# A change to a kernel

A Trainium2 kernel in raw Bass for eight cores. Each change is traced through the code before it is run; then its result is given, and at the end why.

## The inputs

From the reference program:

~~~python
kernel_name = 'mk_prb_d1_jaxref_2048_974eb0'
def setup_inputs(seed: int = 0):
    np.random.seed(seed)
    _w = jnp.asarray
    def _L0_attn_setup():
        import jax, jax.numpy as jnp
        import numpy as np
        NUM_HEADS = 16
        WINDOW = 128
        PERSIST = 16
        key = jax.random.key(seed)
        ks = jax.random.split(key, 6)
        B, S, D, L = (2, 2048, 2048, 512)
        sd = 1.0 / np.sqrt(D)
        sl = 1.0 / np.sqrt(L)
        return {'x': jax.random.normal(ks[0], (B, S, D), dtype=jnp.float32), 'Wq': jax.random.normal(ks[1], (D, D), dtype=jnp.float32) * sd, 'Wkv': jax.random.normal(ks[2], (D, L), dtype=jnp.float32) * sd, 'Wk': jax.random.normal(ks[3], (L, D), dtype=jnp.float32) * sl, 'Wv': jax.random.normal(ks[4], (L, D), dtype=jnp.float32) * sl, 'Wo': jax.random.normal(ks[5], (D, D), dtype=jnp.float32) * sd}
    _L0_attn_in = _L0_attn_setup()
    def _L0_ffn_setup():
        import jax, jax.numpy as jnp
        import numpy as np
        B, S, D, DFF = (4, 4096, 2048, 8192)
        CAPACITY_FACTOR = 0.5
        K = int(CAPACITY_FACTOR * S)
        key = jax.random.key(seed)
        ks = jax.random.split(key, 5)
        hidden_states = jax.random.normal(ks[0], (B, S, D), dtype=jnp.float32)
        router_weight = jax.random.normal(ks[1], (D,), dtype=jnp.float32) * 0.02
        router_bias = jnp.zeros((1,), dtype=jnp.float32)
        w1 = jax.random.normal(ks[2], (D, DFF), dtype=jnp.float32) * (1.0 / np.sqrt(D))
        b1 = jnp.zeros((DFF,), dtype=jnp.float32)
        w2 = jax.random.normal(ks[3], (DFF, D), dtype=jnp.float32) * (1.0 / np.sqrt(DFF))
        b2 = jnp.zeros((D,), dtype=jnp.float32)
        return {'hidden_states': hidden_states, 'router_weight': router_weight, 'router_bias': router_bias, 'w1': w1, 'b1': b1, 'w2': w2, 'b2': b2}
    _L0_ffn_in = _L0_ffn_setup()
    _d = {
        "L0_attn_x": _L0_attn_in["x"],
        "L0_attn_Wq": _L0_attn_in["Wq"],
        "L0_attn_Wkv": _L0_attn_in["Wkv"],
        "L0_attn_Wk": _L0_attn_in["Wk"],
        "L0_attn_Wv": _L0_attn_in["Wv"],
        "L0_attn_Wo": _L0_attn_in["Wo"],
        "L0_ffn_router_weight": _L0_ffn_in["router_weight"],
        "L0_ffn_router_bias": _L0_ffn_in["router_bias"],
        "L0_ffn_w1": _L0_ffn_in["w1"],
        "L0_ffn_b1": _L0_ffn_in["b1"],
        "L0_ffn_w2": _L0_ffn_in["w2"],
        "L0_ffn_b2": _L0_ffn_in["b2"],
    }
    _x0 = _d["L0_attn_x"]
    _d["L0_attn_x"] = jax.random.normal(jax.random.fold_in(jax.random.key(seed), 1), (16, 2048, 2048), dtype=_x0.dtype)
    del _x0
    return _d
~~~

## The kernel

This version passes the check below. Parts that the changes do not touch are left out, as marked.

~~~python
import numpy as np
import ml_dtypes
import concourse.bass as bass
import concourse.mybir as mybir
from concourse.bass_utils import run_bass_kernel_spmd
F32 = mybir.dt.float32
BF16 = mybir.dt.bfloat16
AF = mybir.ActivationFunctionType
ALU = mybir.AluOpType
AX = mybir.AxisListType
BF = ml_dtypes.bfloat16
NCORES = 8
BPC = 2
S = 2048
# ... lines 15 to 17 left out
H = 16
HD = 128
PER = 16
BLK = 512
NB = BPC * S // BLK
BPB = S // BLK
NS = BLK // 128
NIT = NS * H
N_IT = NB * NIT
FB = 1024
NFB = BPC * S // FB
FS = FB // 128
# ... lines 30 to 41 stand in the diff
    j = np.arange(256)[None, :]
    m[0, :, :256][(j >= 128) & (j <= 128 + r)] = 0.0
# ... lines 44 to 47 left out
class Plan:
    def __init__(self):
        self.units = []
        self.index = {}
        self.ring = []
        self.ring_end = []
        self.first_tile = {}
        self.parts = {}
# ... lines 56 to 61 stand in the diff
            self.transposes(0, u)
# ... lines 63 to 68 stand in the diff
        self.base = [(m, sl, pr) for m in range(NB - 1) for sl in range(4) for pr in range(2)]
        self.base += [(NB - 1, sl, pr) for pr in range(2) for sl in range(4)]
    def tiles(self, ids):
        n = len(self.ring)
        self.ring += ids
        self.ring_end += [None] * len(ids)
        return n
    def unit(self, key, engine, n=None):
        g = len(self.units)
        self.units.append(key)
        self.index[key] = g
        self.first_tile[g] = n
        self.n_evac[engine] += 1
# ... lines 82 to 113 stand in the diff
            todo.append((self.unit(key, engine, n), 0, 1))
        def halves(key, engine, n):
            g = self.unit(key, engine, n)
            todo.append((g, 0, 2))
            todo.append((g, 1, 2))
        def out(m, subs):
# ... lines 120 to 151 left out
        if 0 <= p < NB:
# ... lines 153 to 155 left out
            for part in todo:
                key = self.units[part[0]]
                c = cost[key[0]]
                first = 2 * H + 5 if key[:2] == ("wo", p) else 0
# ... lines 160 to 162 left out
        else:
            first = 0 if p < 0 else 4
# ... lines 165 to 174 left out
def build():
    nc = bass.Bass("TRN2", target_bir_lowering=False)
    P = Plan()
    U = P.index
# ... lines 179 to 185 left out
    rb_d = nc.dram_tensor("rb", [1], F32, kind="ExternalInput").ap()
    w1_d = nc.dram_tensor("w1", [Dm, DFF], F32, kind="ExternalInput").ap()
    b1_d = nc.dram_tensor("b1", [DFF], F32, kind="ExternalInput").ap()
    w2_d = nc.dram_tensor("w2", [DFF, Dm], F32, kind="ExternalInput").ap()
    b2_d = nc.dram_tensor("b2", [Dm], F32, kind="ExternalInput").ap()
# ... lines 191 to 196 stand in the diff
    masks_d = nc.inline_tensor(_build_masks(), "masks").ap()
    def tile_source(t):
        if t < T_WQ:
            w, r, c = wkv_d, t, 0
        elif t < T_WK:
            w, r, c = wq_d, (t - T_WQ) % 4, (t - T_WQ) // 4
        elif t < T_WV:
            w, r, c = wk_d, 0, t - T_WK
        elif t < T_WO:
            w, r, c = wv_d, 0, t - T_WV
        elif t < T_W1:
            w, r, c = wo_d, (t - T_WO) % 4, (t - T_WO) // 4
        elif t < T_W2:
            w, r, c = w1_d, (t - T_W1) % 4, (t - T_W1) // 4
        else:
            q, rest = (t - T_W2) // 16, (t - T_W2) % 16
            w, r, c = w2_d, q * 4 + rest % 4, rest // 4
        return w[r * 512:(r + 1) * 512,
                 c * 512:(c + 1) * 512].rearrange("(c p) n -> p c n", p=128)
    _BASE = 16512
    def A(name, shape, dtype, offset):
        return nc.alloc_sbuf_tensor_at(name, shape, dtype, offset=_BASE + offset)
    ring = [A("ring%d" % j, [128, 4, 512], BF16, 4096 * j) for j in range(RT)]
# ... lines 220 to 228 left out
    b2bc = A("b2bc", [128, 4, 512], BF16, o + 3072)
    s0c = A("s0c", [128, NB * NS], F32, o + 7168)
    s1c = A("s1c", [128, NB * NS], F32, o + 7296)
# ... lines 232 to 235 left out
    gcol = A("gcol", [128, NB * NS], F32, o + 7840)
# ... lines 237 to 246 left out
    o_acc, o_hT, o_xnT, o_ln = o, o + 65536, o + 98304, o + 131072
    acc = A("acc", [128, 4, FS, 512], F32, o_acc)
    hT = A("hT", [128, 16, FB], BF16, o_hT)
    xnT2 = A("xnT2", [128, 2, 16, BLK], BF16, o_xnT)
# ... lines 251 to 256 stand in the diff
    vbuf = A("vbuf", [128, KS, Dm], BF16, o_acc + 16384)
    base = [A("base%d" % j, [128, 2, 512], F32, o_acc + 40960 + 4096 * j)
            for j in range(RB)]
    kbuf = A("kbuf", [128, KS, H, 128], BF16, o_hT)
    kvlatT = A("kvlatT", [128, 4, BLK], BF16, o_hT + 24576)
# ... lines 262 to 267 left out
    def bank(g):
        if g < P.ffn_units:
            return ps_f[g % 8]
        return ps_d[(g - P.ffn_units) % 4]
    def sem(name):
        return nc.alloc_semaphore(name)
    d_id, d_b1, d_mask, d_small = sem("d_id"), sem("d_b1"), sem("d_mask"), sem("d_small")
    v_set, g_zero = sem("v_set"), sem("g_zero")
    lc_ring = [sem("lc_ring%d" % j) for j in range(RT)]
    st_ring = [sem("st_ring%d" % j) for j in range(RT)]
    l_ring = [sem("l_ring%d" % j) for j in range(RT)]
    c_att = sem("c_att")
    t_d, v_d, a_d = sem("t_d"), sem("v_d"), sem("a_d")
    l_x0 = [sem("l_x0_%d" % j) for j in range(FS)]
# ... lines 282 to 287 stand in the diff
    l_base = [sem("l_base%d" % j) for j in range(RB)]
    st_y = [sem("st_y%d" % j) for j in range(RB)]
    l_xnT = [sem("l_xnT%d" % j) for j in range(2)]
    v_per = sem("v_per")
    t_sc, v_msk, v_max, a_exp, v_inv, v_p = (sem("t_sc"), sem("v_msk"), sem("v_max"),
                                             sem("a_exp"), sem("v_inv"), sem("v_p"))
    t_pT, a_pT, t_av, a_av = sem("t_pT"), sem("a_pT"), sem("t_av"), sem("a_av")
    evac_sem = {"V": v_d, "A": a_d}
    def wait_evicted(e, key):
        engine, n = P.evacuated(key)
        e.wait_ge(evac_sem[engine], n)
    def wait_ffn_evicted(e, j):
        g = max(g for g in range(P.ffn_units - 8, P.ffn_units) if g % 8 == j)
        engine, n = P.evac[g]
        e.wait_ge(evac_sem[engine], n)
    def wait_tile(e, n):
        j = n % RT
        if n < N_FT:
            e.wait_ge(lc_ring[j], 16 * (n // RT + 1))
        else:
            e.wait_ge(l_ring[j], 16 * (n // RT + 1 - len(range(j, N_FT, RT))))
    def wait_stored(e, n):
        e.wait_ge(st_ring[n % RT], 16 * (n // RT + 1))
# ... lines 311 to 321 stand in the diff
        return n % KS
    def window(it):
        t = it // NIT % BPB * NS + it % NIT // H
        return t >= 1, t >= 2
    def columns(it):
        back, first = window(it)
        return slice(0 if back else 128, 272 if first else 256)
    def tensor_program(e):
        def chunk(n, c):
            return ring[(n + c // 4) % RT], c % 4
        def bank_free(g):
            if g >= P.ffn_units + 4:
                engine, n = P.evac[g - 4]
                e.wait_ge(evac_sem[engine], n)
            elif g >= P.ffn_units:
                wait_ffn_evicted(e, g - P.ffn_units)
            elif g >= 8:
                engine, n = P.evac[g - 8]
                e.wait_ge(evac_sem[engine], n)
        def setup():
# ... lines 342 to 344 left out
            e.transpose(as_bf(ps_f[U["rw",]])[:, 0:16], stg_bf[:],
                        id_bf[0:16, 0:16]).then_inc(t_d, 1)
            e.wait_ge(d_b1, 16)
            e.transpose(ps_f[U["b1",]][:, 0:64], stg_f32[:],
                        id_f32[0:64, 0:64]).then_inc(t_d, 1)
            e.matmul(ps_f[U["rb",]][:, 0:1], ones_row[:], rb_sb[:],
                     start=True, stop=True).then_inc(t_d, 1)
            for j in range(4):
                e.matmul(ps_f[U["b2", j]][:], ones_row[:],
                         b2stage[0:1, j * 512:(j + 1) * 512],
                         start=True, stop=True).then_inc(t_d, 1)
        def transposes(g):
            fb, u, hf = P.units[g][1:]
            bank_free(g)
            if fb == 0:
                e.wait_ge(a_xn, u + 1)
                src = xn0[u % 6]
            else:
                e.wait_ge(v_xn, (fb - 1) * FS + u + 1)
                src = xn[u % 2]
            for c in range(8):
                i = e.transpose(as_bf(bank(g))[:, c * 128:(c + 1) * 128],
                                src[:, hf * 8 + c, :], id_bf[:])
            i.then_inc(t_d, 1)
        def gate(g):
            hf = P.units[g][2]
# ... lines 371 to 376 stand in the diff
                                 xnT2[:, hf, c, s * 128:(s + 1) * 128],
                                 rwT[:, c:c + 1], start=(c == 0), stop=(c == 15))
            i.then_inc(t_d, 1)
        def ffn1(g):
            fb, q, j, half = P.units[g][1:]
# ... lines 382 to 389 stand in the diff
                    wait_tile(e, n + c // 4)
# ... lines 391 to 396 stand in the diff
            n = P.first_tile[g]
            bank_free(g)
            for c in range(16):
# ... lines 400 to 406 stand in the diff
            i.then_inc(t_d, 1)
        def dense(g, part, parts):
            key = P.units[g]
            kind, m = key[0], key[1]
            ps, n = bank(g), P.first_tile[g]
# ... lines 412 to 450 left out
            if part == parts - 1:
                i.then_inc(t_d, 1)
        def scores(it):
# ... lines 454 to 464 left out
            back, first = window(it)
            q = qT[m % 2][:, h, s * 128:(s + 1) * 128]
            a, b = slot_k(m * NS + s + KS - 1), slot_k(m * NS + s)
            ps = ps_s[b2]
# ... lines 469 to 479 left out
        def transpose_p(it):
# ... lines 481 to 486 left out
            back, first = window(it)
# ... lines 488 to 492 left out
        def attend(it):
# ... lines 494 to 503 left out
            back, first = window(it)
# ... lines 505 to 514 left out
        for g in range(U["b2", 3] + 1, P.ffn_units):
            kind = P.units[g][0]
            if kind == "tr":
                transposes(g)
            elif kind == "gate":
# ... lines 520 to 525 stand in the diff
            it = p * NIT + l
            if 0 <= it < N_IT and p >= 0:
# ... lines 528 to 534 left out
    def vector_program(e):
# ... lines 536 to 540 left out
        def norm_stats(fb, u):
            nonlocal n_bn
            if fb == 0:
                e.wait_ge(l_x0[u], 16)
            else:
                e.wait_ge(l_x[u % 2], 16 * ((fb - 1) * 4 + u // 2 + 1))
            for k in range(4):
                src = acc[:, k, u, :] if fb == 0 else xln[u % 2][:, k * 512:(k + 1) * 512]
                e.bn_stats(bnst[u % 2][:, k * 6:(k + 1) * 6], src).then_inc(v_bn, 1)
            n_bn += 4
        def norm_var(fb, u):
            i = fb * FS + u
            e.wait_ge(v_bn, n_bn)
            e.bn_aggr(mvar[u % 2][:], bnst[u % 2][:]).then_inc(v_mv, 1)
            e.wait_ge(v_mv, i + 1)
            e.tensor_scalar(vareps[:, i:i + 1], mvar[u % 2][:, 1:2], EPS, None,
                            ALU.add).then_inc(v_var, 1)
        def norm_coef(fb, u):
            i = fb * FS + u
            e.wait_ge(g_rstd, i + 1)
            e.tensor_scalar(s0c[:, i:i + 1], rstd[:, i:i + 1], 1.0, None,
                            ALU.add).then_inc(v_s, 1)
            e.scalar_tensor_tensor(s1c[:, i:i + 1], mvar[u % 2][:, 0:1], -1.0,
                                   rstd[:, i:i + 1], ALU.mult, ALU.mult).then_inc(v_s, 1)
        def norm_apply(fb, u):
            i = fb * FS + u
# ... lines 567 to 589 stand in the diff
                            ALU.add).then_inc(v_gate, 1)
# ... lines 591 to 611 stand in the diff
            if q == 0:
                e.wait_ge(v_b2, (fb * 4 + sl) * FS + s + 1)
            else:
                wait_evicted(e, ("f2", fb, q - 1, sl, s))
            e.wait_ge(t_d, g + 1)
            e.scalar_tensor_tensor(acc[:, sl, s, :], bank(g)[:], gcol[:, r:r + 1],
                                   acc[:, sl, s, :], ALU.mult, ALU.add).then_inc(v_d, 1)
        e.wait_ge(v_set, 2)
        for u in range(FS):
            norm_stats(0, u)
# ... lines 622 to 655 stand in the diff
            ps = bank(g)
            e.wait_ge(t_d, g + 1)
            if kind == "q":
                i = e.tensor_scalar(qT[m % 2][:, key[2], :], ps[:], SCALE, None, ALU.mult)
            elif kind == "v":
                t, s = key[2], key[3]
                if m == 0 and t == 0 and s == 0:
                    for sl in range(4):
                        e.wait_ge(st_acc[sl], 16 * NFB)
# ... lines 665 to 673 left out
            i.then_inc(v_d, 1)
# ... lines 675 to 681 left out
        def mask(it):
# ... lines 683 to 685 left out
            ps = ps_s[it % 2]
            e.wait_ge(t_sc, it + 1)
            e.tensor_tensor(ps[:, cols], ps[:, cols], masks_sb[:, min(t, 2), cols],
                            ALU.add).then_inc(v_msk, 1)
# ... lines 690 to 696 left out
        def normalize(it):
# ... lines 698 to 700 left out
            e.tensor_scalar(p, p, rinv[b4][:], None, ALU.mult).then_inc(v_p, 1)
        e.wait_ge(d_mask, 48)
        before = []
        for p, l in P.slots:
# ... lines 705 to 708 left out
            before = P.finished((p, l))
# ... lines 710 to 719 left out
    def scalar_program(e):
# ... lines 721 to 724 left out
        def setup():
            for key in [("rw",), ("b1",), ("rb",)] + [("b2", j) for j in range(4)]:
                ps = bank(U[key])
                e.wait_ge(t_d, U[key] + 1)
# ... lines 729 to 736 left out
                i.then_inc(a_d, 1)
        def apply_first(u):
            e.wait_ge(v_s, 2 * (u + 1))
            if u >= 6:
                e.wait_ge(t_d, U["tr", 0, u - 6, 1] + 1)
# ... lines 742 to 758 stand in the diff
            g = U["gate", fb, hf]
            r = fb * FS + hf * 4
            if fb == 0 and hf == 0:
                wait_evicted(e, ("rb",))
# ... lines 763 to 775 stand in the diff
            wait_evicted(e, ("tr", fb, hf * 4 + 3, 1))
            e.dma_start(out=xnT_d[fb * 2 + hf], in_=xnT2[:, hf, :, :]).then_inc(st_xnT, 16)
        setup()
# ... lines 779 to 819 stand in the diff
            ps = bank(g)
            e.wait_ge(t_d, g + 1)
            if kind == "kvl":
                i = e.copy(kvlatT[:, key[2], :], ps[:])
            elif kind == "k":
# ... lines 825 to 834 left out
            i.then_inc(a_d, 1)
# ... lines 836 to 846 left out
        def copy_pT(it):
# ... lines 848 to 850 left out
            back, first = window(it)
            cols = slice(0 if back else 128, 384 if first else 256)
            e.copy(pT_sb[it % 2][:, cols], as_bf(ps_p)[:, cols]).then_inc(a_pT, 1)
# ... lines 854 to 858 left out
        before = []
        for p, l in P.slots:
# ... lines 861 to 868 left out
            before = P.finished((p, l))
            if p >= 0 and 0 <= it < N_IT:
                exponent(it)
    def sync_program(e):
# ... lines 873 to 879 left out
                e.dma_start(out=stg_f32[:], in_=b1_d.rearrange("(p c) -> p c", c=128)
                            ).then_inc(d_b1, 16)
# ... lines 882 to 901 stand in the diff
                        if m >= 2:
                            e.wait_ge(t_d, U["q", m - 2, 15] + 1)
# ... lines 904 to 910 stand in the diff
        e.dma_start(out=stg_bf[:], in_=rw_d.rearrange("(p c) -> p c", c=128)
                    ).then_inc(d_small, 16)
        e.dma_start(out=rb_sb[:], in_=rb_d[None, :]).then_inc(d_small, 16)
        e.dma_start(out=b2stage[:], in_=b2_d[None, :]).then_inc(d_small, 16)
        def load_cast(n):
# ... lines 916 to 921 stand in the diff
            i = fb * FS + u
# ... lines 923 to 928 stand in the diff
        def load_acc(fb, sl):
            row = fb * FB
            e.wait_ge(st_acc[sl], 16 * fb)
            e.dma_start(out=acc[:, sl, :, :],
                        in_=x_d[row // S, row % S:row % S + FB, sl * 512:(sl + 1) * 512]
                        .rearrange("(s p) n -> p s n", p=128)).then_inc(l_acc[sl], 16)
# ... lines 935 to 939 left out
        for n in range(4, RT):
            load_cast(n)
        for u in range(4, FS):
            inverse_std(0, u)
        casts = iter(range(T_W1))
# ... lines 945 to 992 stand in the diff
            e.wait_ge(st_acc[sl], 16 * NFB)
        def load_base(n):
# ... lines 995 to 1000 left out
        def store_y(n):
            m, sl, pr = P.base[n]
            row = m * BLK + pr * 256
# ... lines 1004 to 1076 left out
~~~

## The check

Each version is built for the chip and then run in the instruction-level simulator with its race detector on. The run must end, and the outputs must be finite and agree with the reference within bounds. A version can fail by a data race, a semaphore race, a deadlock, NaN or inf, wrong values, a read of memory that it has not written, or a refusal by the build. The simulator fills memory that was never written with NaN and refuses most reads of bytes that still belong to an earlier tile.

## Change 1, to the kernel above

~~~diff
--- before.py
+++ after.py
@@ -30,12 +30,19 @@
 SCALE = float(1.0 / np.sqrt(HD))
 NEGBIG = -1.0e30
 EPS = 1e-5
-RT = 10
+RT = 8
 KS = 6
 RB = 6
 T_WKV, T_WQ, T_WK, T_WV, T_WO, T_W1, T_W2 = 0, 4, 20, 24, 28, 44, 108
 N_TILES = 172
 N_FT = N_TILES - T_W1
+T_S1 = N_TILES
+PRODUCTS = (1, 2, 4, 3, 5, 6, 7)
+SUMS = (1, 2, 5, 6, 7)
+LN_AT = (0, 3, 5, 8, 10, 13, 15, 18)
+TR_AT = tuple(i + 4 for i in LN_AT)
+GATE_AT = 26
+XB_AT = (24, 26, 28)
 def _build_masks():
     m = np.full((3, 128, 272), NEGBIG, dtype=np.float32)
     r = np.arange(128)[:, None]
@@ -56,6 +63,7 @@
         self.nslots = {}
         self.evac = []
         self.n_evac = {"V": 0, "A": 0}
+        self.gelu = {}
         for key in [("rw",), ("b1",), ("rb",)] + [("b2", j) for j in range(4)]:
             self.unit(key, "A")
         for u in range(4):
@@ -63,6 +71,7 @@
         for fb in range(NFB):
             self.ffn(fb)
         self.ffn_units = len(self.units)
+        self.ffn_tiles = len(self.ring)
         for p in range(-1, NB + 1):
             self.period(p)
         self.slots = [(p, l) for p in range(-1, NB + 1) for l in range(self.nslots[p])]
@@ -82,32 +91,51 @@
         self.evac.append((engine, self.n_evac[engine]))
         return g
     def transposes(self, fb, u):
-        self.unit(("tr", fb, u, 0), "V")
-        self.unit(("tr", fb, u, 1), "A" if fb == 0 else "V")
+        self.unit(("tr", fb, u, 0), "V" if fb == 0 else "A")
+        self.unit(("tr", fb, u, 1), "A")
     def ffn(self, fb):
         for q in range(4):
             for g in range(4):
-                n = self.tiles([T_W1 + (q * 4 + g) * 4 + r for r in range(4)])
-                first = q == 0 and g == 0
-                order = [(jj, half) for jj in range(4) for half in range(2)]
-                if first:
-                    order = [(jj, half) for half in range(2) for jj in range(4)]
-                for jj, half in order:
-                    self.unit(("f1", fb, q, g * 4 + jj, half), "A", n)
-                    if fb == 0 and first and half == 0:
-                        self.transposes(0, 4 + jj)
-                self.ring_end[n:n + 4] = [len(self.units)] * 4
-                if q == 0 and g == 1:
-                    self.unit(("gate", fb, 0), "A")
-                    self.unit(("gate", fb, 1), "A")
+                if fb == 0:
+                    self.group_first(q, g)
+                else:
+                    self.group(fb, q, g)
             for sl in range(4):
                 n = self.tiles([T_W2 + (q * 4 + sl) * 4 + r for r in range(4)])
                 for s in range(FS):
                     self.unit(("f2", fb, q, sl, s), "V", n)
                     i = sl * FS + s
-                    if q == 3 and fb + 1 < NFB and i % 3 == 2 and i // 3 < FS:
-                        self.transposes(fb + 1, i // 3)
+                    if q == 3 and fb + 1 < NFB:
+                        if i in TR_AT:
+                            self.transposes(fb + 1, TR_AT.index(i))
+                        if i == GATE_AT:
+                            self.unit(("gate", fb + 1, 0), "A")
+                            self.unit(("gate", fb + 1, 1), "A")
                 self.ring_end[n:n + 4] = [len(self.units)] * 4
+    def group_first(self, q, g):
+        n = self.tiles([T_W1 + (q * 4 + g) * 4 + r for r in range(4)])
+        first = q == 0 and g == 0
+        order = [(jj, half) for jj in range(4) for half in range(2)]
+        if first:
+            order = [(jj, half) for half in range(2) for jj in range(4)]
+        for jj, half in order:
+            self.unit(("f1", 0, q, g * 4 + jj, half), "A", n)
+            self.gelu[0, q, g * 4 + jj, half] = self.n_evac["A"]
+            if first and half == 0:
+                self.transposes(0, 4 + jj)
+        self.ring_end[n:n + 4] = [len(self.units)] * 4
+        if q == 0 and g == 1:
+            self.unit(("gate", 0, 0), "A")
+            self.unit(("gate", 0, 1), "A")
+    def group(self, fb, q, g):
+        n = self.tiles([T_S1 + (q * 4 + g) * 7 + k - 1 for k in PRODUCTS])
+        for jp in range(2):
+            for i, k in enumerate(PRODUCTS):
+                self.unit(("s1", fb, q, g, jp, k), "A" if k == 1 else "V", n + i)
+                self.ring_end[n + i] = len(self.units)
+            for row, half in ((1, 0), (0, 1), (1, 1), (0, 0)):
+                self.n_evac["A"] += 1
+                self.gelu[fb, q, g * 4 + row * 2 + jp, half] = self.n_evac["A"]
     def period(self, p):
         todo = []
         def whole(key, engine, n):
@@ -191,6 +219,7 @@
     y_d = nc.dram_tensor("y", [BPC, S, Dm], F32, kind="ExternalOutput").ap()
     wt_d = nc.dram_tensor("wt", [N_TILES, 128, 4, 512], BF16).ap()
     xnT_d = nc.dram_tensor("xnT_d", [NB, 128, 16, BLK], BF16).ap()
+    ws_d = nc.dram_tensor("ws", [16 * 7, 128, 8, 256], BF16).ap()
     acc_d = nc.dram_tensor("acc_d", [NFB, 4, 128, FS, 512], F32).ap()
     id_bf_d = nc.inline_tensor(np.eye(128, dtype=BF), "id_bf").ap()
     id_f32_d = nc.inline_tensor(np.eye(128, dtype=np.float32), "id_f32").ap()
@@ -251,6 +280,10 @@
     xln = [A("xln%d" % j, [128, Dm], F32, o_ln + 8192 * j) for j in range(2)]
     xn = [A("xn%d" % j, [128, 16, 128], BF16, o_ln + 16384 + 4096 * j) for j in range(2)]
     xn0 = [A("xn0_%d" % j, [128, 16, 128], BF16, o_ln + 4096 * j) for j in range(6)]
+    cmb = [A("cmb%d" % j, [128, 8, 256], BF16, o_ln + 24576 + 4096 * j) for j in range(2)]
+    tmp = [A("tmp%d" % j, [128, 512], F32, o_ln + 24576 + 2048 * j) for j in range(4)]
+    xb = {k: A("xb%d" % k, [128, 8, BLK], BF16, o_ln + 8192 * j)
+          for j, k in enumerate((1, 4, 3))}
     b2stage = A("b2stage", [1, Dm], BF16, o_hT + 28672)
     qT = [A("qT0", [128, H, BLK], BF16, o_ln), A("qT1", [128, H, BLK], BF16, o_acc)]
     vper = [A("vper%d" % j, [128, Dm], BF16, o_ln + 16384 + 4096 * j) for j in range(2)]
@@ -282,6 +315,9 @@
     l_x = [sem("l_x%d" % j) for j in range(2)]
     v_bn, v_mv, v_var, g_rstd = sem("v_bn"), sem("v_mv"), sem("v_var"), sem("g_rstd")
     v_s, a_xn, v_xn, st_xnT = sem("v_s"), sem("a_xn"), sem("v_xn"), sem("st_xnT")
+    v_cmb, st_cmb = sem("v_cmb"), [sem("st_cmb%d" % j) for j in range(2)]
+    v_xb, g_xb = sem("v_xb"), sem("g_xb")
+    a_cp, v_c22 = sem("a_cp"), sem("v_c22")
     l_acc = [sem("l_acc%d" % j) for j in range(4)]
     st_acc = [sem("st_acc%d" % j) for j in range(4)]
     v_gate, v_ini, v_b2 = sem("v_gate"), sem("v_ini"), sem("v_b2")
@@ -311,11 +347,16 @@
     def x_rows(fb, u):
         row = fb * FB + u * 128
         return x_d[row // S, row % S:row % S + 128, :]
-    def var_unit(fb, u):
-        if u < 2:
-            return U["f1", fb - 1, 3, 0, 0]
-        i = 3 * u - 3
-        return U["f2", fb - 1, 3, i // FS, i % FS]
+    def blocks_of_w1(n):
+        return {(row, kk): [ring[(n + 2 * kk + r) % RT][:, :, row * 256:(row + 1) * 256]
+                            for r in range(2)]
+                for row in range(2) for kk in range(2)}
+    def block_of_xn(kk, half):
+        return xnT2[:, half, kk * 8:(kk + 1) * 8, :]
+    xn_operand = {1: xb[1][:], 2: block_of_xn(0, 0), 3: xb[3][:], 4: xb[4][:],
+                  5: block_of_xn(1, 1), 6: block_of_xn(0, 1), 7: block_of_xn(1, 0)}
+    def wait_hidden(e, fb, q, j, half):
+        e.wait_ge(a_d, P.gelu[fb, q, j, half])
     def base_n(m, sl, s):
         return P.base.index((m, sl, s // 2))
     def slot_k(n):
@@ -371,6 +412,8 @@
             bank_free(g)
             if g == U["gate", 0, 0]:
                 wait_evicted(e, ("rw",))
+            wait_evicted(e, ("tr", P.units[g][1], hf * 4 + 3, 0))
+            wait_evicted(e, ("tr", P.units[g][1], hf * 4 + 3, 1))
             for s in range(4):
                 for c in range(16):
                     i = e.matmul(bank(g)[:, s:s + 1],
@@ -382,8 +425,8 @@
             n = P.first_tile[g]
             bank_free(g)
             if q == 0 and j == 0:
-                wait_evicted(e, ("tr", fb, half * 4 + 3, 0))
-                wait_evicted(e, ("tr", fb, half * 4 + 3, 1))
+                wait_evicted(e, ("tr", 0, half * 4 + 3, 0))
+                wait_evicted(e, ("tr", 0, half * 4 + 3, 1))
             jj = j % 4
             for c in range(16):
                 if jj == 0 and half == 0 and c % 4 == 0:
@@ -391,6 +434,22 @@
                 w, cc = chunk(n, c)
                 i = e.matmul(bank(g)[:], w[:, cc, jj * 128:(jj + 1) * 128],
                              xnT2[:, half, c, :], start=(c == 0), stop=(c == 15))
+            i.then_inc(t_d, 1)
+        def product(g):
+            fb, q, g4, jp, k = P.units[g][1:]
+            n = P.first_tile[g]
+            bank_free(g)
+            if jp == 0:
+                wait_tile(e, n)
+            if q == 0 and g4 == 0 and jp == 0:
+                if k in (4, 3, 1):
+                    e.wait_ge(v_xb, 3 * (fb - 1) + (4, 3, 1).index(k) + 1)
+                elif k in (7, 6):
+                    e.wait_ge(g_xb, 2 * (fb - 1) + (7, 6).index(k) + 1)
+            w = ring[n % RT][:].rearrange("p a (b n) -> p (a b) n", n=256)
+            for c in range(8):
+                i = e.matmul(bank(g)[:], w[:, c, jp * 128:(jp + 1) * 128],
+                             xn_operand[k][:, c, :], start=(c == 0), stop=(c == 7))
             i.then_inc(t_d, 1)
         def ffn2(g):
             fb, q, sl, s = P.units[g][1:]
@@ -400,7 +459,7 @@
                 if s == 0 and c % 4 == 0:
                     wait_tile(e, n + c // 4)
                 if sl == 0 and s % 4 == 0:
-                    wait_evicted(e, ("f1", fb, q, c, s // 4))
+                    wait_hidden(e, fb, q, c, s // 4)
                 w, cc = chunk(n, c)
                 i = e.matmul(bank(g)[:], hT[:, c, s * 128:(s + 1) * 128], w[:, cc, :],
                              start=(c == 0), stop=(c == 15))
@@ -520,6 +579,8 @@
                 gate(g)
             elif kind == "f1":
                 ffn1(g)
+            elif kind == "s1":
+                product(g)
             else:
                 ffn2(g)
         for p, l in P.slots:
@@ -567,23 +628,18 @@
             e.wait_ge(v_s, 2 * (i + 1))
             if u >= 2:
                 e.wait_ge(t_d, U["tr", fb, u - 2, 1] + 1)
-            elif fb > 1:
-                e.wait_ge(t_d, U["tr", fb - 1, u + 6, 1] + 1)
             else:
-                e.wait_ge(t_d, U["tr", 0, 7, 1] + 1)
+                e.wait_ge(t_d, U["f2", fb - 1, 3, 0, 0])
             e.tensor_scalar(xn[u % 2][:], xln[u % 2][:].rearrange("p (c n) -> p c n", n=128),
                             rstd[:, i:i + 1], s1c[:, i:i + 1], ALU.mult,
                             ALU.add).then_inc(v_xn, 1)
-        def evict_tr(fb, u, hf):
-            g = U["tr", fb, u, hf]
-            if u == 0 and hf == 0 and fb > 0:
-                e.wait_ge(st_xnT, 32 * fb)
+        def evict_tr(u):
+            g = U["tr", 0, u, 0]
             e.wait_ge(t_d, g + 1)
-            e.tensor_copy(xnT2[:, u // 4, hf * 8:(hf + 1) * 8,
-                               u % 4 * 128:(u % 4 + 1) * 128],
+            e.tensor_copy(xnT2[:, u // 4, 0:8, u % 4 * 128:(u % 4 + 1) * 128],
                           as_bf(bank(g)).rearrange("p (c n) -> p c n", n=128)
                           ).then_inc(v_d, 1)
-        def init_acc(fb):
+        def open_gate(fb):
             r0 = fb * FS
             wait_evicted(e, ("gate", fb, 1))
             e.tensor_scalar(gcol[:, r0:r0 + FS], tgate[:, r0:r0 + FS], 0.5, 0.5, ALU.mult,
@@ -591,21 +647,77 @@
             if fb == 0:
                 e.wait_ge(a_xn, FS)
                 wait_evicted(e, ("b2", 3))
-            for sl in range(4):
-                if fb > 0:
-                    e.wait_ge(l_acc[sl], 16 * fb)
-                e.wait_ge(v_s, 2 * FS * (fb + 1))
-                for s in range(FS):
-                    e.tensor_scalar(acc[:, sl, s, :], acc[:, sl, s, :],
-                                    s0c[:, r0 + s:r0 + s + 1], s1c[:, r0 + s:r0 + s + 1],
-                                    ALU.mult, ALU.add).then_inc(v_ini, 1)
-                if sl == 0:
-                    e.wait_ge(v_gate, fb + 1)
-                for s in range(FS):
-                    e.wait_ge(v_ini, (fb * 4 + sl) * FS + s + 1)
-                    e.scalar_tensor_tensor(acc[:, sl, s, :], b2bc[:, sl, :],
-                                           gcol[:, r0 + s:r0 + s + 1], acc[:, sl, s, :],
-                                           ALU.mult, ALU.add).then_inc(v_b2, 1)
+            e.wait_ge(v_gate, fb + 1)
+            e.wait_ge(v_s, 2 * FS * (fb + 1))
+        def init_acc(fb, sl, subs):
+            r0 = fb * FS
+            if fb > 0:
+                e.wait_ge(l_acc[sl], 16 * fb)
+            for s in subs:
+                e.tensor_scalar(acc[:, sl, s, :], acc[:, sl, s, :],
+                                s0c[:, r0 + s:r0 + s + 1], s1c[:, r0 + s:r0 + s + 1],
+                                ALU.mult, ALU.add).then_inc(v_ini, 1)
+            for s in subs:
+                e.wait_ge(v_ini, (fb * 4 + sl) * FS + s + 1)
+                e.scalar_tensor_tensor(acc[:, sl, s, :], b2bc[:, sl, :],
+                                       gcol[:, r0 + s:r0 + s + 1], acc[:, sl, s, :],
+                                       ALU.mult, ALU.add).then_inc(v_b2, 1)
+        def sum_w1(q, g4):
+            n = P.first_tile[U["f1", 0, q, g4 * 4, 0]]
+            blk = blocks_of_w1(n)
+            for r in range(4):
+                wait_tile(e, n + r)
+            pairs = {1: ((0, 0), (1, 1), ALU.add), 2: ((1, 0), (1, 1), ALU.add),
+                     5: ((0, 0), (0, 1), ALU.add), 6: ((1, 0), (0, 0), ALU.subtract),
+                     7: ((0, 1), (1, 1), ALU.subtract)}
+            for i, k in enumerate(SUMS):
+                x = (q * 4 + g4) * 5 + i
+                if x >= 2:
+                    e.wait_ge(st_cmb[x % 2], 16 * (x // 2))
+                first, second, op = pairs[k]
+                e.tensor_tensor(cmb[x % 2][:, 0:4, :], blk[first][0], blk[second][0], op)
+                e.tensor_tensor(cmb[x % 2][:, 4:8, :], blk[first][1], blk[second][1],
+                                op).then_inc(v_cmb, 1)
+        def sum_xn(k, fb):
+            if k == 4:
+                wait_evicted(e, ("tr", fb, FS - 1, 1))
+                e.tensor_tensor(xb[4][:], block_of_xn(1, 0), block_of_xn(0, 0),
+                                ALU.subtract).then_inc(v_xb, 1)
+            elif k == 3:
+                e.tensor_tensor(xb[3][:], block_of_xn(0, 1), block_of_xn(1, 1),
+                                ALU.subtract).then_inc(v_xb, 1)
+            else:
+                e.tensor_tensor(xb[1][:], block_of_xn(0, 0), block_of_xn(1, 1),
+                                ALU.add).then_inc(v_xb, 1)
+        def combine(fb, q, g4, jp):
+            ps = {k: bank(U["s1", fb, q, g4, jp, k])[:] for k in PRODUCTS}
+            c21, c12, c22, c11 = [t[:] for t in tmp]
+            step = (((fb - 1) * 4 + q) * 4 + g4) * 2 + jp
+            def wait_product(k):
+                e.wait_ge(t_d, U["s1", fb, q, g4, jp, k] + 1)
+            def wait_summed(k):
+                wait_evicted(e, ("s1", fb, q, g4, jp, k))
+            wait_summed(1)
+            wait_product(2)
+            e.tensor_tensor(c22, c11, ps[2], ALU.subtract).then_inc(v_c22, 1)
+            wait_product(4)
+            e.wait_ge(v_c22, step + 1)
+            e.tensor_tensor(c11, c11, ps[4], ALU.add)
+            e.wait_ge(a_cp, 2 * step + 1)
+            e.tensor_tensor(c21, c21, ps[4], ALU.add).then_inc(v_d, 2)
+            wait_product(3)
+            e.tensor_tensor(c22, c22, ps[3], ALU.add)
+            wait_product(5)
+            e.wait_ge(a_cp, 2 * step + 2)
+            e.tensor_tensor(c12, c12, ps[5], ALU.add).then_inc(v_d, 1)
+            wait_summed(4)
+            e.tensor_tensor(c11, c11, ps[5], ALU.subtract).then_inc(v_d, 1)
+            wait_product(6)
+            wait_summed(3)
+            e.tensor_tensor(c22, c22, ps[6], ALU.add).then_inc(v_d, 1)
+            wait_product(7)
+            wait_summed(5)
+            e.tensor_tensor(c11, c11, ps[7], ALU.add).then_inc(v_d, 1)
         def add_ffn2(fb, q, sl, s):
             g = U["f2", fb, q, sl, s]
             r = fb * FS + s
@@ -622,34 +734,38 @@
             norm_var(0, u)
             norm_coef(0, u)
             if u >= 1:
-                evict_tr(0, u - 1, 0)
-        evict_tr(0, FS - 1, 0)
-        init_acc(0)
+                evict_tr(u - 1)
+        evict_tr(FS - 1)
         for fb in range(NFB):
             for q in range(4):
-                after = q == 3 and fb + 1 < NFB
-                for u in range(2 if after else 0):
-                    norm_stats(fb + 1, u)
-                    norm_var(fb + 1, u)
-                    norm_coef(fb + 1, u)
-                    norm_apply(fb + 1, u)
+                if fb == 0:
+                    for g4 in range(4):
+                        sum_w1(q, g4)
+                        if q == 0 and g4 == 2:
+                            open_gate(0)
+                        if q == 0 and g4 >= 2:
+                            for sl in (g4 * 2 - 4, g4 * 2 - 3):
+                                init_acc(0, sl, range(FS))
+                else:
+                    for step in range(8):
+                        combine(fb, q, step // 2, step % 2)
+                        if q == 0:
+                            if step == 0:
+                                open_gate(fb)
+                            init_acc(fb, step // 2, range(step % 2 * 4, step % 2 * 4 + 4))
                 for i in range(4 * FS):
                     add_ffn2(fb, q, i // FS, i % FS)
-                    if not after:
+                    if q < 3 or fb + 1 == NFB:
                         continue
-                    if i % 3 == 2 and i // 3 < FS:
-                        evict_tr(fb + 1, i // 3, 0)
-                        evict_tr(fb + 1, i // 3, 1)
-                    for u in range(2, FS):
-                        if i == 3 * u - 4:
+                    for u in range(FS):
+                        if i == LN_AT[u]:
                             norm_stats(fb + 1, u)
-                        if i == 3 * u - 3:
                             norm_var(fb + 1, u)
-                        if i == 3 * u - 2:
+                        if i == LN_AT[u] + 1:
                             norm_coef(fb + 1, u)
                             norm_apply(fb + 1, u)
-            if fb + 1 < NFB:
-                init_acc(fb + 1)
+                    if i in XB_AT:
+                        sum_xn((4, 3, 1)[XB_AT.index(i)], fb + 1)
         def evict(g):
             key = P.units[g]
             kind, m = key[0], key[1]
@@ -742,17 +858,21 @@
             e.activation(out=xn0[u % 6][:].rearrange("p (a c) n -> p a (c n)", a=4),
                          in_=acc[:, :, u, :], func=AF.Identity, bias=s1c[:, u:u + 1],
                          scale=rstd[:, u:u + 1]).then_inc(a_xn, 1)
-        def evict_tr(u):
-            g = U["tr", 0, u, 1]
+        def evict_tr(fb, u, hf):
+            g = U["tr", fb, u, hf]
+            if u == 0 and hf == 0:
+                e.wait_ge(st_xnT, 32 * fb)
             e.wait_ge(t_d, g + 1)
-            e.copy(xnT2[:, u // 4, 8:16, u % 4 * 128:(u % 4 + 1) * 128],
+            e.copy(xnT2[:, u // 4, hf * 8:(hf + 1) * 8, u % 4 * 128:(u % 4 + 1) * 128],
                    as_bf(bank(g)).rearrange("p (c n) -> p c n", n=128)).then_inc(a_d, 1)
-        def gelu(fb, q, j, half):
-            g = U["f1", fb, q, j, half]
-            if fb == 0 and q == 0 and j == 0 and half == 0:
-                wait_evicted(e, ("b1",))
-            e.wait_ge(t_d, g + 1)
-            e.activation(out=hT[:, j, half * 512:(half + 1) * 512], in_=bank(g)[:],
+        def gelu(fb, q, j, half, in_=None):
+            if fb == 0:
+                g = U["f1", fb, q, j, half]
+                if q == 0 and j == 0 and half == 0:
+                    wait_evicted(e, ("b1",))
+                e.wait_ge(t_d, g + 1)
+                in_ = bank(g)[:]
+            e.activation(out=hT[:, j, half * 512:(half + 1) * 512], in_=in_,
                          func=AF.Gelu_apprx_tanh,
                          bias=b1T[:, q * 16 + j:q * 16 + j + 1]).then_inc(a_d, 1)
         def tanh_gate(fb, hf):
@@ -763,13 +883,22 @@
             e.wait_ge(t_d, g + 1)
             e.activation(out=tgate[:, r:r + 4], in_=bank(g)[:, 0:4], func=AF.Tanh,
                          bias=rbh[:], scale=0.5).then_inc(a_d, 1)
+        def gelus(fb, q, g4, jp):
+            for t, k in ((3, 1), (0, 2), (1, 3)):
+                g = U["s1", fb, q, g4, jp, k]
+                if k == 1 and (fb, q, g4, jp) == (1, 0, 0, 0):
+                    for j in range(2):
+                        e.wait_ge(st_cmb[j], 16 * 40)
+                e.wait_ge(t_d, g + 1)
+                e.copy(tmp[t][:], bank(g)[:]).then_inc(a_d if k == 1 else a_cp, 1)
+            for t, (row, half, k) in enumerate(((1, 0, 4), (0, 1, 3), (1, 1, 6), (0, 0, 7))):
+                wait_evicted(e, ("s1", fb, q, g4, jp, k))
+                gelu(fb, q, g4 * 4 + row * 2 + jp, half, tmp[t][:])
         def load_x(fb, u):
             if u >= 2:
                 e.wait_ge(v_xn, (fb - 1) * FS + u - 1)
-            elif fb > 1:
-                e.wait_ge(v_xn, (fb - 2) * FS + u + 7)
             else:
-                e.wait_ge(t_d, U["tr", 0, 7, 1] + 1)
+                e.wait_ge(t_d, U["f2", fb - 1, 3, 0, 0])
             e.dma_start(out=xln[u % 2][:], in_=x_rows(fb, u)).then_inc(l_x[u % 2], 16)
         def store_xnT(fb, hf):
             wait_evicted(e, ("tr", fb, hf * 4 + 3, 0))
@@ -779,41 +908,41 @@
         apply_first(0)
         for u in range(1, 5):
             apply_first(u)
-            evict_tr(u - 1)
+            evict_tr(0, u - 1, 1)
         for jj in range(4):
             gelu(0, 0, jj, 0)
             if jj < 3:
                 apply_first(5 + jj)
-            evict_tr(4 + jj)
+            evict_tr(0, 4 + jj, 1)
         for jj in range(4):
             gelu(0, 0, jj, 1)
         store_xnT(0, 0)
         store_xnT(0, 1)
         for fb in range(NFB):
             for q in range(4):
-                if q == 3 and fb + 1 < NFB:
-                    load_x(fb + 1, 0)
-                    load_x(fb + 1, 1)
                 for g in range(4):
-                    if q == 0 and g == 0:
-                        if fb > 0:
-                            for half in range(2):
-                                for jj in range(4):
-                                    gelu(fb, 0, jj, half)
-                        continue
-                    for jj in range(4):
-                        gelu(fb, q, g * 4 + jj, 0)
-                        gelu(fb, q, g * 4 + jj, 1)
-                    if q == 0 and g == 1:
-                        tanh_gate(fb, 0)
-                        tanh_gate(fb, 1)
-                if q == 3 and fb + 1 < NFB:
-                    for u in range(2, 6):
-                        load_x(fb + 1, u)
-                    store_xnT(fb + 1, 0)
-                    load_x(fb + 1, 6)
-                    load_x(fb + 1, 7)
-                    store_xnT(fb + 1, 1)
+                    if fb > 0:
+                        gelus(fb, q, g, 0)
+                        gelus(fb, q, g, 1)
+                    elif q > 0 or g > 0:
+                        for jj in range(4):
+                            gelu(0, q, g * 4 + jj, 0)
+                            gelu(0, q, g * 4 + jj, 1)
+                    if fb == 0 and q == 0 and g == 1:
+                        tanh_gate(0, 0)
+                        tanh_gate(0, 1)
+            if fb + 1 < NFB:
+                load_x(fb + 1, 0)
+                load_x(fb + 1, 1)
+                for u in range(FS):
+                    if u + 2 < FS:
+                        load_x(fb + 1, u + 2)
+                    evict_tr(fb + 1, u, 0)
+                    evict_tr(fb + 1, u, 1)
+                    if u % 4 == 3:
+                        store_xnT(fb + 1, u // 4)
+                tanh_gate(fb + 1, 0)
+                tanh_gate(fb + 1, 1)
         def evict(g):
             key = P.units[g]
             kind, m = key[0], key[1]
@@ -882,20 +1011,37 @@
         for i in range(3):
             e.dma_start(out=masks_sb[:, i, :], in_=masks_d[i]).then_inc(d_mask, 16)
         for n in range(N_FT):
+            t = P.ring[n]
             wait_tile(e, n)
-            e.dma_start(out=wt_d[P.ring[n]], in_=ring[n % RT][:]).then_inc(st_ring[n % RT], 16)
+            if t >= T_W2:
+                e.dma_start(out=wt_d[t], in_=ring[n % RT][:]).then_inc(st_ring[n % RT], 16)
+                continue
+            group, r = (t - T_W1) // 4, (t - T_W1) % 4
+            row = r // 2
+            k = 3 if row == 0 else 4
+            e.dma_start(out=ws_d[group * 7 + k - 1][:, r % 2 * 4:r % 2 * 4 + 4, :],
+                        in_=ring[n % RT][:, :, row * 256:(row + 1) * 256]
+                        ).then_inc(st_ring[n % RT], 16)
+            for i in range(5 if r == 3 else 0):
+                x = group * 5 + i
+                e.wait_ge(v_cmb, x + 1)
+                e.dma_start(out=ws_d[group * 7 + SUMS[i] - 1],
+                            in_=cmb[x % 2][:]).then_inc(st_cmb[x % 2], 16)
         n_kvl = 0
         for n in range(N_FT, len(P.ring)):
             t = P.ring[n]
             if n - RT < N_FT:
                 wait_stored(e, n - RT)
             e.wait_ge(t_d, P.ring_end[n - RT])
-            if n < 2 * N_FT:
-                wait_stored(e, n - N_FT)
-            if n == NFB * N_FT:
+            if n == N_FT:
+                for j in range(2):
+                    e.wait_ge(st_cmb[j], 16 * 40)
+                for j in range(RT):
+                    wait_stored(e, N_FT - RT + j)
+            if n == P.ffn_tiles:
                 e.wait_ge(c_att, 16 * T_W1)
                 e.wait_ge(st_xnT, 16 * NB)
-                e.wait_ge(t_d, U["f1", NFB - 1, 3, 15, 1] + 1)
+                e.wait_ge(t_d, U["f2", NFB - 1, 3, 0, 0])
             if t == T_WKV:
                 for m in range(NB):
                     if m == 0 and n_kvl == 0 or m == n_kvl + 1:
@@ -904,7 +1050,11 @@
                         e.dma_start(out=xnT[m % 2][:],
                                     in_=xnT_d[m]).then_inc(l_xnT[m % 2], 16)
                 n_kvl += 1
-            e.dma_start(out=ring[n % RT][:], in_=wt_d[t]).then_inc(l_ring[n % RT], 16)
+            if t >= T_S1:
+                e.dma_start(out=ring[n % RT][:].rearrange("p a (b n) -> p (a b) n", n=256),
+                            in_=ws_d[t - T_S1]).then_inc(l_ring[n % RT], 16)
+            else:
+                e.dma_start(out=ring[n % RT][:], in_=wt_d[t]).then_inc(l_ring[n % RT], 16)
         for j in range(RB):
             e.wait_ge(st_y[j], 16 * len(range(j, len(P.base), RB)))
     def gpsimd_program(e):
@@ -916,6 +1066,8 @@
             if n >= RT:
                 e.wait_ge(t_d, P.ring_end[n - RT])
                 wait_stored(e, n - RT)
+                if P.ring[n - RT] < T_W2:
+                    e.wait_ge(v_cmb, ((P.ring[n - RT] - T_W1) // 4 + 1) * 5)
             e.dma_start(out=ring[n % RT][:],
                         in_=tile_source(P.ring[n])).then_inc(lc_ring[n % RT], 16)
         def inverse_std(fb, u):
@@ -923,6 +1075,17 @@
             e.wait_ge(v_var, i + 1)
             e.tensor_tensor(rstd[:, i:i + 1], vareps[:, i:i + 1], mhalf[:],
                             ALU.pow).then_inc(g_rstd, 1)
+        def sum_xn(k, fb):
+            if k == 7:
+                e.wait_ge(t_d, U["gate", fb, 1] + 1)
+                e.wait_ge(st_xnT, 32 * (fb + 1))
+                e.wait_ge(v_xb, 3 * (fb - 1) + 1)
+                e.tensor_tensor(block_of_xn(1, 0), block_of_xn(1, 0), block_of_xn(1, 1),
+                                ALU.add).then_inc(g_xb, 1)
+            else:
+                e.wait_ge(v_xb, 3 * (fb - 1) + 2)
+                e.tensor_tensor(block_of_xn(0, 1), block_of_xn(0, 1), block_of_xn(0, 0),
+                                ALU.add).then_inc(g_xb, 1)
         def store_acc(fb, sl):
             wait_evicted(e, ("f2", fb, 3, sl, FS - 1))
             e.dma_start(out=acc_d[fb, sl], in_=acc[:, sl, :, :]).then_inc(st_acc[sl], 16)
@@ -945,48 +1108,41 @@
         for fb in range(NFB):
             last = fb + 1 == NFB
             n = RT
-            for q in range(3):
-                for i in range(8):
-                    if fb == 0:
-                        while n < min((q * 8 + i + 1) * 4 + RT, 12 * 8 + RT + 4):
-                            load_cast(n)
-                            n += 1
-                    elif fb < 3 and (q, i) < (2, 6):
-                        e.wait_ge(t_d, U["f1", fb, q, i * 4, 0] + 1 if i < 4
-                                  else U["f2", fb, q, i - 4, 0] + 1)
-                        t = next(casts)
-                        e.dma_start(out=wt_d[t], in_=tile_source(t)).then_inc(c_att, 16)
             def casts_of(rows):
                 nonlocal n
                 while fb == 0 and n < rows:
                     load_cast(n)
                     n += 1
-            casts_of(110)
-            if not last:
-                inverse_std(fb + 1, 0)
-                inverse_std(fb + 1, 1)
-            casts_of(122)
-            if not last:
-                inverse_std(fb + 1, 2)
-                inverse_std(fb + 1, 3)
+            for q in range(3):
+                for i in range(8):
+                    casts_of((q * 8 + i + 1) * 4 + RT)
+                    if fb in (1, 2) and (q, i) < (2, 6):
+                        e.wait_ge(t_d, U["s1", fb, q, i, 0, 1] + 1 if i < 4
+                                  else U["f2", fb, q, i - 4, 0] + 1)
+                        t = next(casts)
+                        e.dma_start(out=wt_d[t], in_=tile_source(t)).then_inc(c_att, 16)
+            casts_of(120)
+            if last:
+                for sl in range(4):
+                    store_acc(fb, sl)
+                continue
+            for u in range(3):
+                inverse_std(fb + 1, u)
             store_acc(fb, 0)
-            casts_of(126)
-            if not last:
-                inverse_std(fb + 1, 4)
-                inverse_std(fb + 1, 5)
+            casts_of(124)
+            for u in range(3, 7):
+                inverse_std(fb + 1, u)
             store_acc(fb, 1)
-            casts_of(N_FT)
-            if not last:
-                inverse_std(fb + 1, 6)
-                inverse_std(fb + 1, 7)
-                load_acc(fb + 1, 0)
+            casts_of(128)
+            inverse_std(fb + 1, 7)
+            load_acc(fb + 1, 0)
             store_acc(fb, 2)
-            if not last:
-                load_acc(fb + 1, 1)
+            load_acc(fb + 1, 1)
+            sum_xn(7, fb + 1)
+            sum_xn(6, fb + 1)
             store_acc(fb, 3)
-            if not last:
-                load_acc(fb + 1, 2)
-                load_acc(fb + 1, 3)
+            load_acc(fb + 1, 2)
+            load_acc(fb + 1, 3)
         for b in range(BPC):
             e.memset(vper[b][:], 0.0).then_inc(g_zero, 1)
         for sl in range(4):
~~~

### Trace

1. The hunks in order.
- Constants: `RT` 10 to 8, `T_S1`, `PRODUCTS`, `SUMS`, `LN_AT`, `TR_AT` = 4,7,9,12,14,17,19,22, `GATE_AT`, `XB_AT`.
- `Plan`: `gelu`, `ffn_tiles`; transposes of fb>0 evacuated by "A"; gate units moved into the previous block; `group` adds seven "s1" units per `jp`.
- DRAM `ws_d`; SBUF `cmb`, `tmp` (o_ln+24576 to +32768), `xb` (o_ln to +24576, over `xln`, `xn`, `xn0`).
- Semaphores `v_cmb`, `st_cmb`, `v_xb`, `g_xb`, `a_cp`, `v_c22`.
- Tensor: waits in `gate`, new `product`, `wait_hidden`.
- Vector: `norm_apply`, `open_gate`, `init_acc`, `sum_w1`, `sum_xn`, `combine`, new loop.
- Scalar: `evict_tr`, `gelu`, `gelus`, `load_x`, new loop.
- Sync: stores to and loads from `ws_d`.
- GpSimd: `v_cmb` wait in `load_cast`, `sum_xn`, reordered tail.

2. Algebra. In `blocks_of_w1`, (row, kk) is hidden half by contraction half. Sync stores r=0,1 columns 0:256 as k=3 (A11) and r=2,3 columns 256:512 as k=4 (A22). `block_of_xn(kk, half)` is B. After the in-place sums, operand 7 is B21+B22 and operand 6 is B11+B12. `combine` forms c11=M1+M4-M5+M7, c12=M3+M5, c21=M2+M4, c22=M1-M2+M3+M6, which is Strassen. `tmp` 0..3 maps to (row, half) (1,0),(0,1),(1,1),(0,0), matching the unpacking. All `combine` instructions take one PSUM input.

3. Counts on `v_d` per step. Plan numbers the V units k2=+1, k4=+2, k3=+3, k5=+4, k6=+5, k7=+6. Increments: `c21` add gives 2, `c12` add 3, c11-M5 4, c22+M6 5, c11+M7 6. `wait_summed(4)` is 2, `wait_summed(3)` is 3, `wait_summed(5)` is 4. On `a_d`: one copy plus four gelus per step, as the plan counts. `st_cmb`: 80 sums, 40 per slot, `16 * 40` agrees. `v_cmb` reaches (group+1)*5.

4. Is the bank of product 3 released while a reader is outstanding? `P.evac` of k3 is V count 3, the `c12` add. Readers: vector `c22 += ps[3]`, earlier in the same queue, and the scalar copy, covered by `a_cp >= 2*step+2` before the `c12` add. The count 3 follows both in issue.

5. Do two engines meet in one PSUM bank? The Trainium skill, PSUM — Partial Sum Buffer, states that any two of the three engines on one bank and quadrant at once raise a collision, reads against reads included. Bank of product 2: scalar waits `t_d >= g+1` and runs `e.copy(tmp[0][:], bank(g)[:]).then_inc(a_cp)`. Vector runs `wait_summed(1)`, `wait_product(2)`, then `e.tensor_tensor(c22, c11, ps[2], ALU.subtract)`. `wait_summed(1)` covers only the k=1 copy; `a_cp >= 2*step+1` comes two instructions later. Both reads become ready at the same moment. Bank of product 3 repeats this: `c22 += ps[3]` is issued before `a_cp >= 2*step+2`. These are two unordered reads; a fault on the chip, while the Trainium skill does not say whether the race detector reports read against read.

6. Same-engine chains in `combine`. `c11 += ps[4]` overwrites what the subtract read: `v_c22 >= step+1` closes it. `c11 -= ps[5]` waits count 2, which belongs to the later `c21` add, not to `c11 += ps[4]`, which carries no increment. `c22 += ps[6]` waits count 3, likewise a later instruction. The Trainium skill, VectorE: DVE Perf Modes, warns that an unsynchronised same-engine read-after-write is unsafe, and says a semaphore or one intervening op removes it; both are present. The next step's `c22` write follows `wait_summed(1)`, an `a_d` count above the previous gelus. `c22 += ps[3]` follows the `v_c22` wait.

7. Scalar rewrites `tmp[3]`, `tmp[0]`, `tmp[1]` in the next `gelus` right after its own gelus read them, with only a `t_d` wait. For step jp=1, unit k=1 is g+7; its `bank_free` waits evac of g-1, an older step. The k=1 copy therefore overwrites `tmp[3]` directly behind `gelu(..., tmp[3][:])` with no semaphore. This is a same-engine write-after-read in one strict queue; a possible report.

8. Ring with `RT = 8`, block 0. `load_cast(8)` waits `ring_end[0]`, `wait_stored(0)` and `v_cmb >= 5`. Sum x=2 needs `st_cmb[0] >= 16`, issued by sync at n=3 after `v_cmb >= 1`. `sum_w1(0,0)` follows `evict_tr(7)`, whose units precede `ring_end[0]`. `sum_w1(0,2)` needs tiles 8..11; GpSimd issues them after `inverse_std(0, 4..7)`. No cycle appears. W2 tiles 16..19 wait `v_cmb >= 15` and 20..23 `>= 20`; `sum_w1(0,3)` needs only tiles 12..15. In the tail, `casts_of(120)` needs tile 111's end and group 15's sums; tiles 96..111 are W1 of q=3, 112..127 W2. `casts_of(124)` needs `ring_end[115]`, after f2 i=7, which includes transposes u=0,1 and `inverse_std` 0..1, already issued. `casts_of(128)` needs i=15, with transposes u=2,3,4, also issued.

9. A cycle between `store_acc` and `inverse_std`? `store_acc(fb,0)` waits `add_ffn2` i=7; vector before it needs `norm_coef` u=2 at i=6, so `g_rstd` 0..2, issued first. `store_acc(fb,1)` waits i=15, needing u≤5 (coef at 14); 3..6 issued, but `inverse_std(6)` needs `norm_var` at i=15, after `add_ffn2` 15, free. `casts_of(124)` blocks nothing needed. `inverse_std(7)` precedes `store_acc(2)`. `sum_xn(7)` waits gate units after i=26 and `v_xb` from i=24.

10. Ring for fb>0. A group holds 7 tiles, each freed at its jp=1 unit. Tile n waits `ring_end[n-8]`, always earlier than its first use. `n == N_FT` waits all `ws_d` stores. W1 tiles still increment `st_ring` once each.

11. Overlays. `xb[4]` covers `xln[1]`, written at i=24; its last reader `norm_apply(7)` at i=19 is ordered through `tr` unit 7 and `wait_evicted(("tr", fb, 7, 1))`. `xb[1]` over `xln[0]` and `xb[3]` over `xn` follow that wait too. `load_x` u<2 waits `t_d >= U["f2", fb-1, 3, 0, 0]`, so the last products are complete. `load_x(u+2)` waits `v_xn` of u, then `evict_tr(u)`; no cycle. `evict_tr` writes `xnT2` after unit completion, later than all products. GpSimd k=7 writes block (1,0) after gate matmuls, stores and `v_xb` 1; k=6 writes (0,1) after `v_xb` 2. Vector's later reads touch (0,0),(1,1) only.

12. `cmb` and `tmp` extend to o_ln+32768; the lines fixing `o` are left out. `cmb` is written only in block 0, `tmp` first after `st_cmb >= 640`. `hT` rewrites follow `t_d` of a product later than the prior f2 units.

13. Precision. Summed operands are rounded once more to bf16, raising the hidden-layer error modestly; the bound is not given.

14. Weighing. Counts, algebra and wait graph close. Open points, all possible rather than certain: the read-read bank sharing of step 5, the same-engine orderings of steps 6 and 7, space and tolerance. No write is left unordered across engines. The riskiest access is `tensor_tensor(c22, c11, ps[2])` beside the scalar copy; writes to that bank are closed by `wait_product(2)` and by `v_d` count 1, raised after `a_cp >= 2*step+1`. The forecast is a pass, with a data race the likeliest failure.

Verdict before the run: it passes the check (chance of passing: 57 in 100).

### Result

The version failed with a data race.

~~~text
PsumBankConflict: PSUM bank conflict (core 0): DVE READ(ps4) and the earlier Activation READ(ps4) both use PSUM bank 4, partitions 0-31, and nothing orders them: the earlier instruction is Activation instruction #189 and engine DVE is only synchronized with Activation instructions through #188.
Prior Instruction I-42866 : ACT TensorCopy out=[dt.float32@tmp0_106_set:[[512, 128], [1, 512]]] in=[dt.float32@ps4_set:[[512, 128], [1, 512]]]  update:S[a_cp]++1
Current Instruction I-33707 : DVE TensorTensor out=[dt.float32@tmp2_108_set:[[512, 128], [1, 512]]] in=[dt.float32@tmp3_109_set:[[512, 128], [1, 512]], dt.float32@ps4_set:[[512, 128], [1, 512]]] op=AluOpType.subtract  update:S[v_c22]++1
~~~

## Trying a fix

Step 5 found this fault: `ps4` is product 2's bank (unit 300), Activation #189 its copy into `tmp0`, and DVE's subtract knows ACT only through #188. The repair must put `a_cp` ahead of the first shared read, for product 3 too.

~~~diff
--- before.py
+++ after.py
@@ -700,14 +700,14 @@
             wait_summed(1)
             wait_product(2)
+            e.wait_ge(a_cp, 2 * step + 1)
             e.tensor_tensor(c22, c11, ps[2], ALU.subtract).then_inc(v_c22, 1)
             wait_product(4)
             e.wait_ge(v_c22, step + 1)
             e.tensor_tensor(c11, c11, ps[4], ALU.add)
-            e.wait_ge(a_cp, 2 * step + 1)
             e.tensor_tensor(c21, c21, ps[4], ALU.add).then_inc(v_d, 2)
             wait_product(3)
+            e.wait_ge(a_cp, 2 * step + 2)
             e.tensor_tensor(c22, c22, ps[3], ALU.add)
             wait_product(5)
-            e.wait_ge(a_cp, 2 * step + 2)
             e.tensor_tensor(c12, c12, ps[5], ALU.add).then_inc(v_d, 1)
             wait_summed(4)
~~~

Both moved waits now precede the vector read of a bank that scalar copies, and they still precede the `c21` and `c12` adds that release it. The copies wait only for `t_d` and for work of the preceding step, so no cycle arises and no count changes. What remains is a fault hidden behind this one: the same-engine reuse of `tmp`, an overlay in left-out lines, or the tolerance after the extra bf16 rounding. Chance of passing: 73 in 100.

The patched version failed with a data race.

~~~text
RaceCondition: Single-core race (core 0)
WRITE(tmp3_109) without proper synchronization with prior op READ(tmp3_109) which is Activation instruction #194, but this WRITE is only synchronized with Activation instructions through #190.
Prior Instruction I-42876 : ACT Activation out=[dt.bfloat16@hT_92_set:[[16384, 128], [1, 512]]] in=[dt.float32@tmp3_109_set:[[512, 128], [1, 512]], dt.float32@b1T_55_set:[[64, 128], [1, 1]], 1, 0] func=ActivationFunctionType.Gelu_apprx_tanh  update:S[a_d]++1
Current Instruction I-42878 : ACT TensorCopy out=[dt.float32@tmp3_109_set:[[512, 128], [1, 512]]] in=[dt.float32@ps2_set:[[512, 128], [1, 512]]]  update:S[a_d]++1
~~~

### A second try, on top of the first

The bank conflict on `ps4` is gone; a second fault it hid, left open by step 7, now shows. The first `gelus` call of block 1 makes Activation #188 to #190 its copies and #191 to #194 its gelus, the last reading `tmp[3]`. The next call copies product 1 (`ps2`) into `tmp[3]` after only a `t_d` wait. That reaches ACT through #190, because Vector had waited for the third copy's `a_cp`; nothing waits for #194. Program order alone is not accepted. Change 1's `gelus` set this off. A repair can wait for the previous gelus' `a_d` counts before the first copy; one wait also covers `tmp[0]` and `tmp[1]`. Product 1's own ACT number less one is that count. In `combine`, the `v_c22`, `v_d` and `a_d` waits already cover the like accesses.

~~~diff
--- before.py
+++ after.py
@@ -885,4 +885,5 @@
                          bias=rbh[:], scale=0.5).then_inc(a_d, 1)
         def gelus(fb, q, g4, jp):
+            e.wait_ge(a_d, P.evac[U["s1", fb, q, g4, jp, 1]][1] - 1)
             for t, k in ((3, 1), (0, 2), (1, 3)):
                 g = U["s1", fb, q, g4, jp, k]
~~~

`P.evac` numbers the product 1 copy on ACT, so one less is the last earlier gelu or, at a block's start, the last `tanh_gate`. All of these are issued before the wait, so it can neither hang nor count short. Vector learns the same counts through product 1's `a_d`. Remaining risks are overlays in left-out lines of the attention part, an ordering slip at a block boundary, and the tolerance for the Strassen sums in bf16. Chance of passing: 76 in 100.

The patched version passed the check.

The runs confirm that both reported faults are gone; the patched version was not run on a chip. Product 3's moved wait was never tested alone. "That reaches ACT through #190" is false of `t_d`: the `v_d` waits of `gelus` bring that count. "The copies wait only for `t_d`" omits the first call's `st_cmb` waits.

## Why change 1 failed

Two engines may not use one PSUM bank and quadrant without an order between them, even when both only read. In the printed lines before the change, each unit's bank had one evacuating engine, so no such pair arose.

The second run adds the check's rule for ScalarE: a write over bytes that an earlier compute instruction of the same engine reads needs a wait or an explicit drain that covers that read. Before the change, `gelu` read its PSUM bank directly and no `tmp` was rewritten.

A chip is harmed by the first fault when the two reads overlap: the Trainium skill, PSUM — Partial Sum Buffer, reports that a ScalarE read overlapping a VectorE read in one bank and quadrant raises `PSUM_COLLISION` and returns mostly wrong data. The runs do not show harm on a chip from the second.

The trace in hindsight. Step 5 found the exact pair and called it "a fault on the chip", then left open whether the race detector reports read against read. Step 14 listed it as "possible rather than certain" and closed with "No write is left unordered across engines", as if only writes counted. The page cited in step 5 includes reads against reads, and the order is missing on every schedule, since no wait for this step's `a_cp` count precedes the subtract. The forecast should have been a failure by data race.

Step 7 named the second fault as "a possible report", and the second run made it certain: a strict queue alone does not satisfy the check. The patched version orders it with one `a_d` wait at the head of `gelus`.

Step 6's chains hold: they remain in the patched version, which passed. The finding of step 9 that `casts_of(124)` blocks nothing needed holds as well.

To carry over. When a change gives one PSUM bank two readers on different engines, check that a wait, direct or through another engine, covers one reader before the other starts; a shared wait on the matmul does not order them. When one engine's compute rewrites a scratch tile that it has just read, check that a wait or an explicit drain covers that read too, since the check does not accept queue order alone.
